# A change to a kernel

A Trainium2 kernel in raw Bass for eight cores. Each change is traced through the code before it is run; then its result is given, and at the end why.

## The inputs

From the reference program:

~~~python
kernel_name = 'mk_adj_preln_d1_adj_r2_325dd4'
~~~

The reference program's inputs, by name, type and shape, before any split over the cores:

~~~text
x: float32 [128, 120, 512]
adj: float32 [120, 120]
L0_gnn_W1: float32 [512, 128]
L0_gnn_b1: float32 [128]
L0_gnn_W2: float32 [128, 512]
L0_gnn_b2: float32 [512]
L0_gnn_g_w: float32 [128, 120]
L0_gnn_g_b: float32 [128]
L0_gnn_th_w: float32 [128, 120]
L0_gnn_th_b: float32 [128]
L0_gnn_ph_w: float32 [128, 120]
L0_gnn_ph_b: float32 [128]
L0_gnn_wo_w: float32 [120, 128]
L0_gnn_wo_b: float32 [120]
L0_gnn_bn_gamma: float32 [120]
L0_gnn_bn_beta: float32 [120]
L0_gnn_bn_mean: float32 [120]
L0_gnn_bn_var: float32 [120]
~~~

## The kernel

This version passes the check below. Parts that the changes do not touch are left out, as marked.

~~~python
from contextlib import ExitStack
import numpy as np
import concourse.bass as bass
from concourse import mybir
from concourse.alu_op_type import AluOpType as ALU
F32, F32R = mybir.dt.float32, mybir.dt.float32r
ACT = mybir.ActivationFunctionType
AX = mybir.AxisListType.X
P = 128
N, D, HID, CORES = 120, 512, 128, 8
BATCH = 128 // CORES
N1 = N + 1
DC = D // P
HALF = D // 2
STEPS = N - 2
# ... lines 16 to 24 stand in the diff
REFINE, LEAF_REFINE = (1, 3), 2
RUN = 15
RUNS = N // RUN
EPS = 2.0 ** -24
LN_EPS = 1e-5
BN_EPS = 1e-5
def shape_constants():
    p = np.arange(P)[:, None]
    n = np.arange(N)[None, :]
    parts = {
# ... lines 35 to 37 left out
        "last": np.broadcast_to(p == N - 1, (P, P)),
        "index": np.broadcast_to(n, (P, N)),
        "row": p,
        "frac": np.broadcast_to(np.arange(1, TRIED_MOST + 1)[None, :], (P, TRIED_MOST)),
# ... lines 42 to 52 left out
        self.engine, self.sem, self.n = engine, sem, 0
    def mark(self, ins):
        self.n += 1
        ins.then_inc(self.sem, 1)
    def wait(self, back=0):
        if self.n > back:
            self.engine.wait_ge(self.sem, self.n - back)
    def link(self, ins):
        self.mark(ins)
        self.wait()
# ... lines 63 to 66 left out
def gnn_block(nc, x, adj, W1, b1, W2, b2, g_w, g_b, th_w, th_b, ph_w, ph_b, wo_w, wo_b,
              bn_gamma, bn_beta, bn_mean, bn_var, consts, out):
    _, at = shape_constants()
    with ExitStack() as ctx:
        def sb(name, *shape):
            return ctx.enter_context(nc.sbuf_tensor(name, list(shape), F32))
        def sbr(name, *shape):
            return ctx.enter_context(nc.sbuf_tensor(name, list(shape), F32R))
        def sem(name):
            return ctx.enter_context(nc.semaphore(name))
        bank = [ctx.enter_context(nc.psum_tensor(f"bank{i}", [P, 512], F32)) for i in range(8)]
# ... lines 78 to 104 left out
        LQ = sb("LQ", P, 2 * N)
        F = sb("F", P, 3 * (STEPS + 2) + 1)
        RXS = sb("RXS", P, 2, N)
        RPS = sb("RPS", P, 2, N)
        yv = sb("yv", P, STEPS)
        sq = sb("sq", P, STEPS)
        SG = sb("SG", P, STEPS)
        SB = sb("SB", P, STEPS)
        v1 = sb("v1", P, STEPS)
        rv = sb("rv", P, STEPS)
        nw = sb("nw", P, STEPS)
# ... lines 116 to 122 stand in the diff
        q2 = sb("q2", P, STEPS)
        k2 = sb("k2", P, STEPS)
        qg = sb("qg", P, STEPS)
        TR = sb("TR", 1, 2 * N + 1)
        T = sb("T", P, 2 * N + 1)
        QT = sb("QT", P, N)
        V = sb("V", P, STEPS)
        VL = sb("VL", P, STEPS)
        dg = sb("dg", P, 4)
        PW = sb("PW", P, 2, STEPS)
# ... lines 133 to 138 left out
        lf = sb("lf", 1, 512)
        LR = sb("LR", 1, 2 * LEAF + 1)
        REC = sb("REC", 1, SWEEPS + 2, 32)
        RS = sb("RS", P, 32)
        RW = sb("RW", 1, 6, SWEEPS + 1)
        nF = sb("nF", 1, SWEEPS)
        PO = sb("PO", P, 2, SWEEPS)
        PB = sb("PB", P, 3, SWEEPS + 1)
        PK = sb("PK", P, 6, SWEEPS + 1)
# ... lines 148 to 163 left out
        PP = sb("PP", P, RUN + 1, 2 * RUNS)
        rP = sb("rP", P, RUN + 1, 2 * RUNS)
# ... lines 166 to 211 left out
        s_setv = sem("setup_on_dve")
        s_bn = sem("batch_norm_ready")
        s_w1 = sem("first_weights_scaled")
        s_x = sem("x_ready")
        s_dx = sem("x_dots")
        s_sq = sem("norm_ready")
        s_ax = sem("x_products")
        s_y = sem("y_ready")
        s_dy = sem("y_dots")
        s_rr = sem("pivot_dot")
# ... lines 222 to 228 stand in the diff
        s_pg = sem("p_ready")
        s_qg = sem("q_ready")
        s_row = sem("update_rows")
        s_xrow = sem("update_x_rows")
        s_rx = sem("x_rows_copied")
        s_Aq = sem("matrix_half_updated")
        s_A = sem("matrix_updated")
        s_end = sem("first_entry")
        s_T = sem("tridiagonal_row_ready_and_spread")
        s_V = sem("reflectors_ready")
        s_G = sem("reflector_dots")
        s_L = sem("reflector_factor_ready")
        s_pw = sem("power_product")
        s_pc = sem("power_copied")
        s_Q = sem("transform_ready")
        s_lw = sem("leaf_square_ready")
# ... lines 245 to 250 stand in the diff
        s_lb = sem("leaf_entry_ready")
        s_lt = sem("leaf_row_ready_and_spread")
        s_rd = sem("sweeps_done")
        s_rec = sem("sweeps_turned")
        s_lp = sem("sweeps_joined_on_dve")
        s_lq = sem("sweeps_joined_on_pe")
        s_tb = sem("leaf_results_turned_and_spread")
        s_lam = sem("largest_eigenvalue_spread")
        s_ind = sem("shifts_compared")
        s_cs = sem("shifts_counted")
# ... lines 261 to 298 left out
        s_pt = sem("probs_upper_ready")
        s_ptl = sem("probs_lower_ready")
        s_fa = sem("out_in_final_sum")
        s_fin = sem("final_product")
        s_res = sem("result_ready")
        s_xr = [sem("residual_loaded_0"), sem("residual_loaded_1")]
        s_st = [sem("stored_0"), sem("stored_1")]
        WEIGHTS = 16
        POOL0 = 4
# ... lines 308 to 314 stand in the diff
            sp.dma_start(C[:, :], consts).then_inc(s_adj, 16)
            for i, v in enumerate((bn_gamma, bn_beta, bn_mean, bn_var, wo_b)):
                sp.dma_start(bn[0:N, i:i + 1], column(v, N)).then_inc(s_w, 16)
            sp.dma_start(b1_col[:, :], column(b1, HID)).then_inc(s_w, 16)
            for t, w, b in ((gwb, g_w, g_b), (thb, th_w, th_b), (phb, ph_w, ph_b)):
                sp.dma_start(t[:, 0:N], w).then_inc(s_w, 16)
                sp.dma_start(t[:, N:N1], column(b, HID)).then_inc(s_w, 16)
            sp.dma_start(wo_sb[0:N, :], wo_w).then_inc(s_w, 16)
            sp.dma_start(w1_sb[:, :, :], W1.rearrange("(c p) h -> p c h", p=P)).then_inc(s_w, 16)
# ... lines 324 to 335 left out
            sp.dma_start(RS[0:SWEEPS, :], REC[0:1, 1:SWEEPS + 1, :]).then_inc(s_rec, 16)
# ... lines 337 to 353 left out
        def _(dve):
# ... lines 355 to 367 left out
            for zeros in (TR[:, :], XB[:, :, :], LR[:, :], REC[:, :, :], RW[:, :, :], PK[:, :, :], lf[:, :], SB[:, :], F[:, :]):
# ... lines 369 to 371 left out
            unit = F[:, 2:2 + 3 * (STEPS + 1)].rearrange("p (k g) -> p k g", g=3)[0:N, :, 0]
# ... lines 373 to 390 left out
            A1 = LQ[0:N, 0:N]
            ch.link(STT(out=A1, in0=A1, scalar=0.5, in1=ident[0:N, 0:N], op0=ALU.mult, op1=ALU.subtract))
            ch.wait()
            dve.tensor_copy(F[0:N - 1, 3:4], A1[0:N - 1, N - 1:N]).then_inc(s_x, 1)
            DX, AX_ = bank[3], bank[7]
            y1, xy, r11 = bank[4][:, 0:STEPS], bank[4][:, 128:128 + STEPS], bank[5][:, 0:STEPS]
            def x_(k, n):
                return F[0:n, 3 * k + 3:3 * k + 4]
# ... lines 399 to 403 left out
            def by_shift(v, n, tried):
                return v.unsqueeze(2).broadcast_to([P, n, tried])
            def by_row(v, n, tried):
                return v.unsqueeze(1).broadcast_to([P, n, tried])
            def bisect(call, n, a, e, an):
# ... lines 409 to 425 left out
                def counts(tried):
                    Q, r0, r1 = shifted(Qs, n, tried), rq[:, 0, 0:tried], rq[:, 1, 0:tried]
                    ch.link(TT(Q, by_shift(a, n, tried), by_row(sg[:, 0:tried], n, tried), ALU.subtract))
                    for i in range(1, h):
# ... lines 430 to 434 left out
                        ch.mark(dve.reciprocal(r0, Q[:, i - 1, :]))
                        if pair:
                            if i > 1:
                                ch.wait(back=1)
                            ch.mark(dve.reciprocal(r1, Q[:, j + 1, :]))
# ... lines 440 to 447 left out
                    ch.link(dve.reciprocal(r1, Q[:, h, :]))
                    ch.link(STT(out=Q[:, h - 1, :], in0=r1, scalar=nE2[:, h:h + 1],
                                in1=Q[:, h - 1, :], op0=ALU.mult, op1=ALU.add))
                    ch.link(TS(Q, Q, 0.0, None, ALU.is_lt))
# ... lines 452 to 480 left out
            def round_whole(n, a):
# ... lines 482 to 491 left out
                for i in range(1, n):
                    j = n - 1 - i
                    ch.wait(back=1)
                    ch.mark(dve.reciprocal(r0, Q[:, i - 1, :]))
                    ch.wait(back=1)
                    ch.mark(dve.reciprocal(r1, B[:, j + 1, :]))
# ... lines 498 to 504 left out
                ch.link(TS(K_, Q, 0.0, None, ALU.is_lt))
# ... lines 506 to 520 left out
                ch.mark(dve.reciprocal(ev[:, 4, 0:n - 1], dn[:, 0:n - 1]))
                ch.mark(dve.reciprocal(ev[:, 3, 1:n], up[:, 1:n]))
# ... lines 523 to 531 left out
            def factors(a):
                ch.mark(TS(DD[:, 0, :], a, lam, None, ALU.subtract))
                ch.mark(TS(DD[:, 1, :], a[:, ::-1], lam, None, ALU.subtract))
                def at_(t, i):
                    return t.rearrange("p g (b i) -> p (g b) i", i=RUN)[:, :, i].unsqueeze(2).broadcast_to([P, 2 * RUNS, 2])
# ... lines 537 to 546 left out
                    ch.mark(TT(ZZ[:, i + 2, :, :], zt[:, :, :], zs_[:, i % 2, :, :], ALU.add))
                ch.wait()
                ends = ZZ[:, RUN:RUN + 2, :, :].rearrange("p i (g b) v -> p i g b v", g=2)
                ch.link(dve.reciprocal(rr[:, :], ends[:, 0, :, 0, 0]))
                ch.link(STT(out=RR[:, :, 1], in0=rr[:, :], scalar=1e30, in1=ends[:, 1, :, 0, 0], op0=ALU.min, op1=ALU.mult))
                for b in range(1, RUNS - 1):
                    ch.link(TT(ry[:, 0, :, :], ends[:, :, :, b, 0], RR[:, :, b].unsqueeze(1).broadcast_to([P, 2, 2]), ALU.mult))
                    ch.link(TT(ry[:, 1, :, :], ry[:, 0, :, :], ends[:, :, :, b, 1], ALU.add))
                    ch.link(dve.reciprocal(rr[:, :], ry[:, 1, 0, :]))
                    ch.link(STT(out=RR[:, :, b + 1], in0=rr[:, :], scalar=1e30, in1=ry[:, 1, 1, :], op0=ALU.min, op1=ALU.mult))
# ... lines 557 to 563 stand in the diff
                    return v.rearrange("p (b i) -> p b i", i=RUN)
                up, dn, ru, rd = (ev[:, i, 0:N] for i in range(1, 5))
                for g, q, r in ((0, dn, rd), (1, up[:, ::-1], ru[:, ::-1])):
                    ch.mark(STT(out=run_view(q), in0=side(rP, g, 0), scalar=1e25, in1=side(PP, g, 1), op0=ALU.min, op1=ALU.mult))
                    ch.mark(STT(out=run_view(r), in0=side(rP, g, 1), scalar=1e25, in1=side(PP, g, 0), op0=ALU.min, op1=ALU.mult))
            def twisted(n, e, an, refine, al, ends_too):
                _, up, dn, ru, rd, z = (ev[:, i, 0:n] for i in range(6))
                ch.wait()
                gam, oh2 = ev[:, 6, 0:n], ev[:, 7, 0:n]
                cum = ev[:, 6, 1:n + 1]
                gs, yt, yb, Pd, Pu = (XB[:, i, 0:n] for i in range(5))
                FD, FU = XB[:, 5, 1:n + 1], XB[:, 6, 0:n]
                if ends_too:
                    ch.mark(dve.reciprocal(rd[:, n - 1:n], dn[:, n - 1:n]))
                    ch.mark(dve.reciprocal(ru[:, 0:1], up[:, 0:1]))
                ch.link(TT(gam, dn, up, ALU.add))
                ch.link(TT(gs, gam, al, ALU.subtract))
                ch.link(absolute(gam, gs))
                ch.link(dve.tensor_reduce(t0, gam, AX, ALU.min))
                ch.link(TS(oh2, gam, t0, None, ALU.is_le))
# ... lines 584 to 624 left out
                    ch.wait(back=1)
                    ch.mark(TT(new, up, gs, ALU.subtract))
                    ch.wait()
                    ch.link(TT(new, new, dn, ALU.add))
                al = ev[:, 0, 0:n]
                ch.mark(TT(al, z, z, ALU.mult))
                ch.mark(dve.tensor_tensor_reduce(gs, z, zs[1], 1.0, 0.0, ALU.mult, ALU.add, bi[:, 11:12]))
                ch.wait(back=1)
                ch.link(dve.tensor_reduce(t0, al, AX, ALU.add))
                ch.mark(TT(t1, t1, bi[:, 11:12], ALU.mult))
# ... lines 635 to 644 stand in the diff
            def wide(v):
                return v.broadcast_to([1, LEAF])
            def o_(s):
                return REC[:, s + 1, 0:LEAF]
            def L_(s):
                return REC[:, s + 1, 16:16 + LEAF]
            done_at = {}
            def did(name, ins):
                lc.mark(ins)
                done_at[name] = lc.n
# ... lines 655 to 661 stand in the diff
                    did("S", dot2(L, S, Lk, X2, init=1e-37))
# ... lines 663 to 694 stand in the diff
                    after("e2")
                    did("rE", dve.reciprocal(rE, e2))
                elif name == "dlt":
                    after("t3", "rE")
                    STT(out=dlt, in0=t3, scalar=0.5, in1=rE, op0=ALU.mult, op1=ALU.mult).then_inc(s_lw, 1)
                elif name == "den":
                    dve.wait_ge(s_lr, s + 1)
                    did("den", STT(out=den, in0=root, scalar=sd, in1=dlt, op0=ALU.mult, op1=ALU.add))
                elif name == "rden":
                    after("den")
                    did("rden", dve.reciprocal(rden, den))
                elif name == "ns":
                    after("rden")
                    STT(out=ns, in0=rden, scalar=e2, in1=dp, op0=ALU.mult, op1=ALU.subtract).then_inc(s_ns, 1)
                elif name == "o":
                    dve.wait_ge(s_ns, s + 1)
                    did("o", TS(o, o_was, ns, 1e-8, ALU.add, ALU.add))
                elif name == "o2":
                    after("o")
                    did("o2", TT(o2, o, o, ALU.mult))
                elif name == "rc2":
                    after("o2")
# ... lines 717 to 737 stand in the diff
                for name in SCHEDULE[half_][i].split():
                    t = s - 1 if name in LATE and half_ == 0 else s
                    if 0 <= t < SWEEPS and k >= LEAF_AT:
                        leaf_step(name, t)
            def leaf_begin():
                ROW = LR[0:1, :]
                ch.mark(TT(ROW[:, 1:LEAF], SB[0:1, 0:LEAF - 1], SB[0:1, 0:LEAF - 1], ALU.mult))
                ch.mark(dve.tensor_copy(ROW[:, LEAF + 1:2 * LEAF + 1], SG[0:1, 0:LEAF]))
                ch.wait(back=1)
                ch.link(TT(ROW[:, 1:LEAF], ROW[:, 1:LEAF], xy[0:1, 0:LEAF - 1], ALU.mult))
# ... lines 748 to 761 left out
                ch.link(dve.reciprocal(t1, t0))
# ... lines 763 to 765 left out
                ch.link(dve.tensor_copy(lf[:, 0:48].rearrange("o (g i) -> o g i", g=3)[:, :, 0:LEAF],
                                        bank[2][0:1, 64:112].rearrange("o (g i) -> o g i", g=3)[:, :, 0:LEAF]))
                ch.link(dve.tensor_reduce(lmin, LAM, AX, ALU.min))
                ch.mark(dve.tensor_copy(base, lmin))
                ch.link(TS(LAM, LAM, lmin, None, ALU.subtract))
# ... lines 771 to 773 left out
                did("S", dve.tensor_reduce(S, L0, AX, ALU.add))
            lc = Chain(dve, s_leaf)
            for k in range(STEPS):
                m = N - 1 - k
                c, n = slice(k, k + 1), m - 1
                if k == LEAF_AT:
                    leaf_begin()
                leaf_part(k, 0)
                dve.wait_ge(s_sq, k + 1)
                ch.mark(TS(sgh[0:m], DX[0:m, 2:3], 0.0, 0.5, ALU.is_lt, ALU.subtract))
# ... lines 784 to 786 left out
                if k > 0:
                    ch.mark(STT(out=av[0:m], in0=x_(k - 1, m), scalar=DX[0:m, 1:2], in1=AX_[0:m, 0:1],
                                op0=ALU.mult, op1=ALU.subtract, reverse1=True))
# ... lines 790 to 792 left out
                ch.mark(STT(out=SG[0:m, c], in0=sq[0:m, c], scalar=1e-9, in1=sgh[0:m], op0=ALU.max, op1=ALU.mult))
                leaf_part(k, 1)
                if k > 0:
                    ch.wait(back=1)
                    STT(out=yv[0:m, c], in0=qg[0:m, k - 1:k], scalar=DX[0:m, 0:1], in1=av[0:m],
                        op0=ALU.mult, op1=ALU.subtract, reverse1=True).then_inc(s_y, 1)
# ... lines 799 to 801 left out
                ch.mark(TT(v1[0:m, c], DX[0:m, 2:3], SG[0:m, c], ALU.subtract))
                dve.reciprocal(SB[0:m, c], SG[0:m, c]).then_inc(s_sb, 1)
                leaf_part(k, 2)
                ch.wait()
                dve.reciprocal(rv[0:m, c], v1[0:m, c]).then_inc(s_rv, 1)
                leaf_part(k, 3)
                dve.wait_ge(s_sb, k + 1)
                dve.wait_ge(s_y, k + 1)
                ch.mark(TT(um[0:m], yv[0:m, c], SB[0:m, c], ALU.mult))
                dve.wait_ge(s_rv, k + 1)
                leaf_part(k, 4)
# ... lines 813 to 815 left out
                ch.mark(TT(dm[0:n], cols[0:n, c] if k > 0 else A1[0:n, n:n + 1], um[0:n], ALU.subtract))
                leaf_part(k, 5)
                dve.wait_ge(s_dy, k + 1)
                ch.mark(STT(out=nw[0:m, c], in0=SB[0:m, c], scalar=xy[0:m, c], in1=y1[0:m, c],
                            op0=ALU.mult, op1=ALU.subtract))
                ch.wait(back=1)
                TT(F[0:n, 3 * k + 4:3 * k + 5], dm[0:n], rv[0:n, c], ALU.mult).then_inc(s_pg, 1)
                leaf_part(k, 6)
                ch.wait()
                dve.wait_ge(s_xms, k + 1)
                STT(out=x_(k + 1, n), in0=xms[0:n, c], scalar=nw[0:n, c], in1=um[0:n],
# ... lines 827 to 843 stand in the diff
                leaf_part(k, 11)
            lc.wait()
            dve.memset(RW[:, 2:6, :], 0.0).then_inc(s_rd, 1)
            a, e = T[:, 0:N], T[:, N:2 * N]
            ch.mark(dve.tensor_copy(TR[0:1, N + 1:N + 1 + STEPS], SG[0:1, :]))
            ch.mark(TT(TR[0:1, 1:1 + STEPS], SB[0:1, :], SB[0:1, :], ALU.mult))
            ch.mark(dve.tensor_copy(TR[0:1, 2 * N - 1:2 * N], x_(STEPS, 1)))
            dve.wait_ge(s_A, STEPS)
            ch.mark(dve.tensor_copy(TR[0:1, N - 1:N], A1[0:1, 0:1]))
# ... lines 853 to 857 left out
            X = F[:, 3:3 + 3 * STEPS].rearrange("p (k g) -> p k g", g=3)[0:N, :, 0]
            ch.mark(TT(V[0:N, :], X, SB[0:N, :], ALU.mult))
# ... lines 860 to 867 left out
            ch.link(dve.reciprocal(dg[0:STEPS, 1:2], dg[0:STEPS, 0:1]))
# ... lines 869 to 887 left out
            negative = rP.rearrange("p i b -> p (i b)")[:, 0:N]
            ch.wait()
            ch.mark(TS(negative, ev[:, 2, 0:N], 0.0, None, ALU.is_lt))
# ... lines 891 to 906 left out
            rows_ = RW[:, :, 0:SWEEPS]
            fr, act_, aa = rows_[:, 0], rows_[:, 3], rows_[:, 2]
            lc.mark(dve.tensor_tensor_scan(RW[:, 4, 0:SWEEPS], fr, fr, 0.0, ALU.add, ALU.bypass))
# ... lines 910 to 915 left out
            lc.mark(TS(act_, rows_[:, 4], LEAF - 2.5, None, ALU.is_lt))
# ... lines 917 to 920 left out
            inA, E, zA, zB, c_, aE7, dA, dB, ndef, sg7, rz, thr = (sgn[:, 16 + 7 * i:23 + 7 * i] for i in range(12))
# ... lines 922 to 929 left out
            lc.mark(dve.tensor_copy(PO[0:LEAF, :, :], bank[5][0:LEAF, 0:128].rearrange("p (g s) -> p g s", g=2)[:, :, 0:SWEEPS]))
            ch.wait()
            ch.mark(absolute(aE7, E))
            lc.mark(dve.tensor_copy(PB[0:LEAF, :, 0:SWEEPS],
                                    bank[6][0:LEAF, 0:3 * (SWEEPS + 1)].rearrange("p (g s) -> p g s", g=3)[:, :, 0:SWEEPS]))
            ch.mark(TS(c_, E, 0.0, 2.0, ALU.is_ge, ALU.mult))
            oT, LT_ = PO[0:LEAF, 0, :], PO[0:LEAF, 1, :]
            thrB, aaB, actB = (PB[0:LEAF, i, 0:SWEEPS] for i in range(3))
            keep, fac, neg, oW = (PK[0:LEAF, i, 0:SWEEPS] for i in range(4))
            latest, Wx = PK[0:LEAF, 4, :], PK[0:LEAF, 5, :]
            lc.wait()
            lc.mark(TT(keep, LT_, thrB, ALU.is_lt))
            ch.wait()
            ch.mark(TS(c_, c_, -1.0, None, ALU.add))
            lc.mark(TT(fac, oT, oT, ALU.mult))
            ch.wait()
            ch.mark(TT(c_, c_, zc[:, 1:8, 0], ALU.mult))
            lc.mark(dve.tensor_tensor_scan(latest[:, 0:SWEEPS][:, ::-1], aaB[:, ::-1], aaB[:, ::-1], 0.0, ALU.max, ALU.max))
            lc.wait()
            lc.mark(STT(out=keep, in0=actB, scalar=0.5, in1=keep, op0=ALU.is_lt, op1=ALU.max))
            ch.wait()
            ch.mark(TT(c_, c_, zc[:, 0:7, LEAF - 1], ALU.add))
# ... lines 952 to 954 left out
            lc.mark(STT(out=neg, in0=latest[:, 1:SWEEPS + 1], scalar=-1.0, in1=aaB, op0=ALU.add, op1=ALU.mult))
# ... lines 956 to 966 left out
            SEG = SWEEPS // 4
# ... lines 968 to 974 left out
            ch.mark(dve.reciprocal(dA, dA))
            dve.wait_ge(s_lq, 2)
            lc.mark(dve.reciprocal(PC[0:LEAF, 4:5], bank[5][0:LEAF, 128:129]))
# ... lines 978 to 980 left out
            ch.mark(dve.reciprocal(dB, dB))
# ... lines 982 to 991 left out
            lc.mark(dve.reciprocal(PC[0:LEAF, 4:5], bank[5][0:LEAF, 128:129]))
# ... lines 993 to 1008 left out
            lc.mark(dve.reciprocal(PC[0:LEAF, 4:5], bank[5][0:LEAF, 128:129]))
# ... lines 1010 to 1014 left out
            ch.mark(absolute(zB, c_))
# ... lines 1016 to 1024 left out
            lc.mark(dve.reciprocal(PC[0:LEAF, 4:5], bank[5][0:LEAF, 128:129]))
            dve.wait_ge(s_setup, 2)
            ch.wait()
            ch.mark(dve.reciprocal(rz[:, 0:1], bi[:, 7:8]))
# ... lines 1029 to 1033 left out
            lc.mark(dve.tensor_copy(PC[0:LEAF, 0:1], Wx[:, SWEEPS:SWEEPS + 1]))
            ch.wait()
            ch.mark(TS(zA, zA, rz[:, 0:1], 2.0 ** 0.5, ALU.mult, ALU.mult))
            lc.mark(TT(oW, oT, Wx[:, 0:SWEEPS], ALU.mult))
# ... lines 1038 to 1041 left out
            ch.mark(TS(thr[:, 0:1], bank[7][:, 0:1], 8.0 * EPS, None, ALU.mult))
            dve.wait_ge(s_lq, 6)
            W, MSK, cs, keep_, c, cL, q, o, oh = (lf[:, 16 + 16 * i:16 + 16 * i + LEAF] for i in range(9))
            (S, SW, Lmax, rSW, dp, e2u, e2, A1, d_l, d_m, dd, Gs, sgnS, fac1, nz, bneg, nneg, Ls) = (
                lf[:, 420 + i:421 + i] for i in range(18))
            fac, base = fac1, lf[:, 440:441]
            lc.mark(dve.tensor_copy(lf[:, 16:64].rearrange("o (g i) -> o g i", g=3)[:, :, 0:LEAF],
                                    bank[3][0:1, 64:112].rearrange("o (g i) -> o g i", g=3)[:, :, 0:LEAF]))
            ch.wait()
            ch.mark(TS(ndef, zA, thr[:, 0:1], None, ALU.is_gt))
            WG = RW[:, 4, 0:SWEEPS]
            lc.mark(dve.tensor_copy(WG, bank[3][0:1, 0:SWEEPS]))
            ch.mark(TS(sg7, c_, 0.0, -2.0, ALU.is_ge, ALU.mult))
            lc.wait()
            lc.mark(dve.tensor_tensor_reduce(RW[:, 5, 0:SWEEPS], WG, PK[0:1, 2, 0:SWEEPS], -1.0, 0.0, ALU.mult, ALU.add, Gs))
# ... lines 1057 to 1069 left out
            lc.mark(dve.tensor_tensor_scan(RW[:, 5, 0:SWEEPS], WG, WG, 1.0, ALU.mult, ALU.bypass))
            ch.mark(TS(nD, ndef, -1.0, 1.0, ALU.mult, ALU.add))
            sgnS = RW[:, 5, SWEEPS - 1:SWEEPS]
# ... lines 1073 to 1079 left out
            lc.mark(dve.tensor_reduce(Lmax, Wk, AX, ALU.max))
# ... lines 1081 to 1083 left out
            lc.mark(dve.reciprocal(rSW, SW))
            ch.wait()
            ch.mark(TT(reach[:, 1:2], d1[:, 0:1], inA[:, 3:4], ALU.mult))
            lc.mark(STT(out=oh, in0=Wk, scalar=Lmax, in1=LAM, op0=ALU.is_ge, op1=ALU.mult))
# ... lines 1088 to 1092 left out
            lc.mark(dve.tensor_reduce(base, oh, AX, ALU.max))
            lc.wait()
            lc.mark(TS(o, LAM, base, None, ALU.subtract))
# ... lines 1096 to 1098 left out
            lc.mark(dot(A1, o, Wk))
            ch.mark(TT(reach[:, 2:3], d1[:, 0:1], nA[:, 1:2], ALU.mult))
            lc.wait()
            lc.mark(TS(dp, A1, rSW, None, ALU.mult))
# ... lines 1103 to 1105 left out
            lc.mark(TS(c, o, dp, None, ALU.subtract))
            ch.wait()
            ch.mark(TT(reach[:, 4:5], d1[:, 0:1], inA[:, 5:6], ALU.mult))
            lc.mark(TS(d_l, dp, base, None, ALU.add))
            lc.wait()
            lc.mark(TT(cL, c, Wk, ALU.mult))
            ch.mark(TT(reach[:, 6:7], d1[:, 0:1], nA[:, 5:6], ALU.mult))
            lc.mark(TT(d_m, Ls, d_l, ALU.subtract))
# ... lines 1114 to 1116 left out
            lc.mark(dot2(q, e2u, cL, c))
# ... lines 1118 to 1120 left out
            lc.mark(TS(e2, e2u, rSW, None, ALU.mult))
            ch.wait()
            ch.mark(dve.tensor_reduce(t0, sg7, AX, ALU.add))
            lc.mark(TT(bneg, d_l, d_m, ALU.is_ge))
            lc.mark(TS(d_m, d_m, lmin, None, ALU.add))
            ch.wait()
            ch.mark(TS(c_[:, 0:1], z[:, 0:1], 0.0, 2.0, ALU.is_ge, ALU.mult))
            lc.mark(TS(d_l, d_l, lmin, None, ALU.add))
            ch.mark(TT(c_[:, 1:2], reach[:, 0:1], nD[:, 0:1], ALU.mult))
            lc.wait()
            lc.mark(STT(out=dd, in0=d_m, scalar=EPS * EPS, in1=d_l, op0=ALU.mult, op1=ALU.mult))
            ch.wait()
            ch.mark(TS(c_[:, 0:1], c_[:, 0:1], -1.0, None, ALU.add))
            lc.wait()
            lc.mark(absolute(dd, dd))
            ch.mark(TT(c_[:, 1:2], c_[:, 1:2], inA[:, 0:1], ALU.mult))
            lc.wait()
            lc.mark(TT(nz, e2, dd, ALU.is_gt))
            lc.mark(TS(cs, cs, 0.0, None, ALU.is_lt))
# ... lines 1140 to 1148 left out
            lc.mark(TS(fac, nneg, 0.0, 2.0, ALU.is_ge, ALU.mult))
# ... lines 1150 to 1156 left out
            dve.tensor_tensor(lf[:, 500:501], sgnS, fac, ALU.mult).then_inc(s_setv, 1)
# ... lines 1158 to 1161 left out
            ch.link(TT(c_[0:N, 0:1], c_[0:N, 0:1], sgn[0:N, 120:121], ALU.mult))
            ch.link(TT(c_[0:N, 0:1], c_[0:N, 0:1], c_[0:N, 1:2], ALU.mult))
            ch.link(TT(t0[0:N], t0[0:N], c_[0:N, 0:1], ALU.add))
# ... lines 1165 to 1215 left out
            def sums(b, par):
                dve.wait_ge(s_exp, DC * (b + 1))
                dve.reciprocal(rsum[:, par, :], ssum[:, par, :]).then_inc(s_rs, 1)
# ... lines 1219 to 1253 left out
        def _(act):
            RX = bank[6], bank[1]
            def p_term(k):
                n = N - 2 - k
                if k >= 2:
                    act.wait_ge(s_A, k - 1)
                act.wait_ge(s_row, k + 1)
                act.activation(RPS[0:n, k % 2, 0:n], bank[0][0:n, 0:n], ACT.Copy,
                               scale=F[0:n, 3 * k + 3:3 * k + 4]).then_inc(s_rx, 1)
            def x_term(k):
                n = N - 2 - k
                act.wait_ge(s_qg, k + 1)
                act.wait_ge(s_xrow, k + 1)
                act.activation(RXS[0:n, k % 2, 0:n], RX[k % 2][0:n, 0:n], ACT.Copy,
# ... lines 1268 to 1274 stand in the diff
            def leaf_root(s):
                act.wait_ge(s_lw, s + 1)
                act.activation(root, dlt, ACT.Sqrt, scale=dlt, bias=e2).then_inc(s_lr, 1)
# ... lines 1278 to 1284 stand in the diff
                act.wait_ge(s_dx, k + 1)
# ... lines 1286 to 1299 stand in the diff
            x_term(STEPS - 1)
            act.wait_ge(s_V, 1)
            act.wait_ge(s_pw, 1)
            act.activation(VT[0:STEPS, :], bank[6][0:STEPS, 0:N][:, ::-1], ACT.Copy)
            act.activation(WT[0:STEPS, :], bank[6][0:STEPS, 0:N], ACT.Copy).then_inc(s_pc, 1)
            act.wait_ge(s_pw, 2)
            act.activation(PT[0:STEPS, 0, :], bank[2][0:STEPS, 128:128 + STEPS], ACT.Copy).then_inc(s_pc, 1)
            for j in range(FACTORS):
                act.wait_ge(s_pw, j + 3)
                if j < FACTORS - 1:
                    act.activation(WT[0:STEPS, :], bank[6][0:STEPS, 0:N], ACT.Copy)
                    act.activation(PW[0:STEPS, 1 - j % 2, :], bank[2][0:STEPS, 0:STEPS], ACT.Copy)
                    act.activation(PT[0:STEPS, 1 - j % 2, :], bank[2][0:STEPS, 128:128 + STEPS],
                                   ACT.Copy).then_inc(s_pc, 1)
                else:
                    act.activation(WT[0:STEPS, :], bank[6][0:STEPS, 0:N][:, ::-1], ACT.Copy,
                                   scale=dg[0:STEPS, 2:3]).then_inc(s_pc, 1)
            act.wait_ge(s_pw, FACTORS + 3)
            act.activation(QT[0:N, :], bank[5][0:N, 0:N], ACT.Copy).then_inc(s_Q, 1)
            def row_sum(b, par):
# ... lines 1320 to 1322 left out
                act.activation(scr[0:N, :], xin[0:N, par, :], ACT.Copy,
# ... lines 1324 to 1335 left out
            def keep_relu_t(b, par):
# ... lines 1337 to 1339 left out
                act.activation(rlT[:, par, :, :], bank[7][:, 0:DC * N].rearrange("p (c n) -> p c n", c=DC),
                               ACT.Copy).then_inc(s_yev, 1)
            def keep_first(b, par):
                act.wait_ge(s_ymm, b + 1)
                act.wait_ge(s_yrstd, b + 1)
                act.activation(Y[0:N, b * HID:(b + 1) * HID], bank[1][0:N, 0:HID], ACT.Copy,
                               scale=st[0:N, par, 5:6]).then_inc(s_act, 1)
# ... lines 1347 to 1358 left out
            act.activation(fw[0:N1, 0:2, :], bank[3][0:N1, 0:2 * HID].rearrange("p (g h) -> p g h", g=2), ACT.Copy)
            act.activation(fwH[0:N1, 0:2, :], bank[3][0:N1, 0:2 * HID].rearrange("p (g h) -> p g h", g=2), ACT.Copy)
            act.activation(b2_all[:, :], bank[4][:, :], ACT.Copy)
            act.activation(w2H[:, :], w2_sb[:, :], ACT.Copy)
            act.wait_ge(s_bn, 4)
            act.activation(woS[0:N, :], wo_sb[0:N, :], ACT.Copy, scale=bnw[0:N, 1:2])
            act.activation(id1[0:N, 0:N], ident[0:N, 0:N], ACT.Copy)
            act.activation(id1[0:N, N:N1], bnw[0:N, 3:4], ACT.Identity, scale=bnw[0:N, 1:2],
# ... lines 1367 to 1370 left out
            act.activation(Yt[0:N, :], bank[1][0:N, 0:N], ACT.Copy).then_inc(s_ur, 1)
            act.wait_ge(s_ur, 3)
            act.activation(UR[0:N, :], bank[2][0:N, 0:N], ACT.Copy).then_inc(s_ur, 1)
# ... lines 1374 to 1379 left out
            def stage1b(b, par):
# ... lines 1381 to 1383 left out
                act.activation(psiH[0:N1, par, :], bank[2][0:N1, 0:HALF], ACT.Copy).then_inc(s_ps, 1)
# ... lines 1385 to 1387 left out
                act.activation(gTH[:, par, :, :], bank[3][:, 0:2 * N].rearrange("p (m n) -> p m n", m=2),
                               ACT.Copy).then_inc(s_gt, 1)
# ... lines 1390 to 1399 left out
            def stage2(b, par):
                if b >= 1:
                    act.wait_ge(s_fin, b)
                for m in range(2):
                    act.wait_ge(s_ptmm, 2 * b + m + 1)
                    act.activation(prH[:, m, :], bank[6 + m][:, :], ACT.Copy).then_inc(s_pt, 1)
# ... lines 1406 to 1419 left out
        def _(pool):
            pool.memset(bi[:, 8:9], -0.5).then_inc(s_pool, 1)
            pool.memset(bi[:, 9:10], -1.0 / D).then_inc(s_pool, 1)
            pool.memset(bi[:, 10:11], D * LN_EPS).then_inc(s_pool, 1)
            pool.memset(bi[:, 13:14], BN_EPS).then_inc(s_pool, 1)
            pool.wait_ge(s_pool, POOL0)
            pool.wait_ge(s_setv, 1)
            pool.tensor_tensor(col[0:N, 7:8], col[0:N, 3:4], bi[0:N, 8:9], ALU.pow).then_inc(s_setup, 1)
            A1 = LQ[0:N, 0:N]
# ... lines 1429 to 1442 stand in the diff
                    pool.wait_ge(s_ax, k + 2)
                pool.tensor_tensor(A1[r, r], A1[r, r], RPS[r, par, r], ALU.subtract).then_inc(s_Aq, 1)
                if k + 1 < STEPS:
                    pool.wait_ge(s_colp, k + 1)
                pool.wait_ge(s_rx, 2 * k + 2)
                if k + 1 < STEPS:
                    pool.tensor_tensor(cols[0:n, k + 1:k + 2], colp[0:n, k + 1:k + 2], RXS[0:n, par, n - 1:n],
                                       ALU.subtract).then_inc(s_col, 1)
# ... lines 1451 to 1476 stand in the diff
                               ALU.mult).then_inc(s_w1, 1)
            def ln(b, par):
                pool.wait_ge(s_ysum, b + 1)
                if b >= 2:
                    pool.wait_ge(s_ysq, b - 1)
                pool.tensor_tensor(st[0:N, par, 1:2], st[0:N, par, 0:1], bi[0:N, 9:10],
                                   ALU.mult).then_inc(s_ymean, 1)
                pool.wait_ge(s_ysq, b + 1)
                pool.tensor_tensor(st[0:N, par, 3:4], st[0:N, par, 2:3], bi[0:N, 10:11],
# ... lines 1486 to 1506 left out
            def normalise(b, par):
# ... lines 1508 to 1510 left out
                for c in range(0, DC, DC // 2):
                    half_ = slice(c, c + DC // 2)
                    pool.tensor_tensor(prn[:, half_, :], pr[:, half_, :],
                                       rsum[:, par, half_].unsqueeze(2).broadcast_to([P, DC // 2, HALF]),
# ... lines 1515 to 1540 left out
        def _(pe):
# ... lines 1542 to 1549 left out
            A1 = LQ[0:N, 0:N]
            def spread(v, n):
                return v.broadcast_to([v.shape[0], n])
# ... lines 1553 to 1565 left out
            def rows(k):
# ... lines 1567 to 1570 left out
                mm(bank[0][0:n, 0:n], spread(F[0:n, 3 * k + 4:3 * k + 5], n), ident[0:n, 0:n], start=True,
                   stop=True).then_inc(s_row, 1)
            def x_rows(k):
# ... lines 1574 to 1576 left out
                mm(RX[k % 2][0:n, 0:n], spread(F[0:n, 3 * k + 3:3 * k + 4], n), ident[0:n, 0:n], start=True,
                   stop=True).then_inc(s_xrow, 1)
            for k in range(STEPS):
                m = N - 1 - k
                x_k = F[0:m, 3 * k + 3:3 * k + 4]
                if k == LEAF_AT:
# ... lines 1583 to 1586 left out
                mm(bank[3][0:m, 0:4], spread(x_k, m), F[0:m, 3 * k:3 * k + 4], start=True, stop=True).then_inc(s_dx, 1)
                if k >= 2:
                    pe.wait_ge(s_A, k - 1)
# ... lines 1590 to 1592 left out
                mm(bank[4][0:m, k:k + 129:128], spread(yv[0:m, k:k + 1], m), F[0:m, 3 * k + 2:3 * k + 4], start=True,
# ... lines 1594 to 1661 left out
            for i in range(2):
                pe.transpose(bank[5][0:LEAF, 64 * i:64 * i + SWEEPS], RS[0:SWEEPS, 16 * i:16 * i + LEAF],
                             ident[0:SWEEPS, 0:SWEEPS])
# ... lines 1665 to 1669 left out
            mm(bank[6][0:LEAF, 0:3 * (SWEEPS + 1)], ones[0:1, 0:LEAF],
               RW[0:1, 1:4, :].rearrange("o g s -> o (g s)"), start=True, stop=True).then_inc(s_lq, 1)
            pe.wait_ge(s_ur, 2)
            mm(bank[2][0:N, 0:N], Yt[0:N, :], QT[0:N, :], start=True, stop=True).then_inc(s_ur, 1)
            for g in range(4):
                pe.wait_ge(s_lp, g + 2)
                mm(bank[5][0:LEAF, 128:129], ones[0:LEAF, 0:LEAF],
                   PK[0:LEAF, 5, (g + 1) * SWEEPS // 4:(g + 1) * SWEEPS // 4 + 1], start=True, stop=True).then_inc(s_lq, 1)
            pe.wait_ge(s_lp, 6)
            mm(bank[3][0:1, 0:SWEEPS], ones[0:LEAF, 0:1], PK[0:LEAF, 3, 0:SWEEPS], start=True, stop=True)
# ... lines 1680 to 1684 left out
            mm(bank[3][0:N, 0:1], ones[0:1, 0:N], lf[0:1, 500:501], start=True, stop=True).then_inc(s_tb, 1)
# ... lines 1686 to 1811 left out
~~~

## The check

Each version is built for the chip and then run in the instruction-level simulator with its race detector on. The run must end, and the outputs must be finite and agree with the reference within bounds. A version can fail by a data race, a semaphore race, a deadlock, NaN or inf, wrong values, a read of memory that it has not written, or a refusal by the build. The simulator fills memory that was never written with NaN and refuses most reads of bytes that still belong to an earlier tile.

## Change 1, to the kernel above

~~~diff
--- before.py
+++ after.py
@@ -16,9 +16,9 @@
 FACTORS = 7
 LEAF = 15
 LEAF_AT = LEAF + 1
-SCHEDULE = (("Lk X2", "S", "rS", "A1", "Ln dp", "", "", "c", "cL c2", "Lmax e2", "t3 rE", "dlt"),
-            ("", "", "", "", "den", "", "", "rden", "ns", "o", "nf f o2", "thr X1 rc2"))
-LATE = ("Lk", "X2")
+SCHEDULE = (("", "rc2", "Lk", "X2", "S", "rS A1", "", "dp", "c", "", "cL", "e2 t3"),
+            ("", "rE", "dlt", "", "Lmax", "", "", "den", "rden", "ns nf", "o", "o2 thr"))
+LATE = ("rc2", "Lk", "X2")
 SWEEPS = 48
 TRIED_FIRST, TRIED, TRIED_LAST = 10, 16, 8
 TRIED_MOST = max(TRIED_FIRST, TRIED, TRIED_LAST)
@@ -116,7 +116,6 @@
         xms = sb("xms", P, STEPS)
         colp = sb("colp", P, STEPS)
         cols = sb("cols", P, STEPS)
-        xsb = sb("xsb", P, STEPS)
         gam = sb("gam", P, STEPS)
         gr = sb("gr", P, STEPS)
         q1 = sb("q1", P, STEPS)
@@ -222,7 +221,8 @@
         s_rv = sem("reciprocals_ready")
         s_sb = sem("norm_reciprocal_ready")
         s_gr = sem("factors_ready")
-        s_xsb = sem("x_over_norm_ready")
+        s_q2 = sem("x_coefficient_sum_ready")
+        s_k2 = sem("x_coefficient_ready")
         s_xms = sem("x_factor_ready")
         s_colp = sem("column_half_updated")
         s_col = sem("column_updated")
@@ -245,6 +245,10 @@
         s_lr = sem("leaf_root_ready")
         s_leaf = sem("leaf_step")
         s_lm = sem("leaf_entry_before_last_ready")
+        s_ln = sem("leaf_normalised")
+        s_lc2 = sem("leaf_squares_ready")
+        s_lf = sem("leaf_far_ready")
+        s_lx = sem("leaf_near_part_ready")
         s_ld = sem("leaf_entries_multiplied")
         s_dp = sem("leaf_mean_ready")
         s_ns = sem("leaf_shift_ready")
@@ -308,7 +312,7 @@
         block = ctx.enter_context(nc.Block())
         def column(v, n):
             return v.rearrange("(n o) -> n o", o=1)
-        t3_done = {}
+        rS_done, c_done, t3_done, nf_done = {}, {}, {}, {}
         @block.sync
         def _(sp):
             sp.dma_start(A0[0:N, :], adj).then_inc(s_adj, 16)
@@ -557,7 +561,8 @@
                 by_run = RR[:, :, :].rearrange("p g b -> p (g b)").unsqueeze(1).broadcast_to([P, RUN + 1, 2 * RUNS])
                 ch.link(TT(PP[:, :, :], ZZ[:, 1:RUN + 2, :, 0], by_run, ALU.mult))
                 ch.link(STT(out=PP[:, :, :], in0=PP[:, :, :], scalar=0.0, in1=ZZ[:, 1:RUN + 2, :, 1], op0=ALU.add, op1=ALU.add))
-                ch.link(dve.reciprocal(rP[:, :, :], PP[:, :, :]))
+                ch.link(TS(rP[:, :, :], PP[:, :, :], 1e-37, None, ALU.add))
+                ch.link(dve.reciprocal(rP[:, :, :], rP[:, :, :]))
                 def side(t, g, lo_):
                     return t[:, lo_:lo_ + RUN, g * RUNS:(g + 1) * RUNS].rearrange("p i b -> p b i")
                 def run_view(v):
@@ -635,10 +640,11 @@
                 ch.mark(dve.reciprocal(bi[:, 12:13], t0))
                 ch.wait()
                 ch.link(STT(out=lam, in0=bi[:, 12:13], scalar=t1, in1=lam, op0=ALU.mult, op1=ALU.add))
-            (S, Lmax, base, A1_, rS, dp, e2, t3, rE, d_l, dlt, sd, d_m, dd, root, den, rden, ns, lmin, e2s) = (
-                lf[:, 400 + i:401 + i] for i in range(20))
-            Ln, c_, cL, c2, o2, rc2, X1, X2, Lk, q1_, q2_, q3_ = (
-                lf[:, 48 + 16 * i:48 + 16 * i + LEAF] for i in range(12))
+            (S, Lmax, base, A1_, rS, dp, e2, t3, rE, d_l, dlt, sd, d_m, dd, root, den, rden, ns, lmin) = (
+                lf[:, 400 + i:401 + i] for i in range(19))
+            Ln, c_, c2, X1, X2, q1_, q2_, q3_ = (
+                lf[:, 48 + 16 * i:48 + 16 * i + LEAF] for i in range(8))
+            cL, o2, rc2, Lk = (bank[2][0:1, 128 + 16 * i:128 + 16 * i + LEAF] for i in range(4))
             LAM, W, L0 = (lf[:, 16 * i:16 * i + LEAF] for i in range(3))
             def dot2(to, acc, a, b, init=0.0):
                 return dve.tensor_tensor_reduce(to, a, b, 1.0, init, ALU.mult, ALU.add, acc)
@@ -655,7 +661,7 @@
             def after(*names):
                 dve.wait_ge(s_leaf, max(done_at[name] for name in names))
             def leaf_step(name, s):
-                nf, f, thr = nF[:, s:s + 1], RW[:, 0, s:s + 1], RW[:, 1, s:s + 1]
+                nf, thr = nF[:, s:s + 1], RW[:, 1, s:s + 1]
                 o, o_was, L = o_(s), o_(s - 1), L_(s)
                 if name == "S" and s > 0:
                     after("X2")
@@ -663,32 +669,30 @@
                 elif name == "rS":
                     after("S")
                     did("rS", dve.reciprocal(rS, S))
+                    rS_done[s] = lc.n
                 elif name == "A1":
                     after("S")
                     did("A1", dot2(q3_, A1_, o_was, L))
                 elif name == "Lmax":
                     after("S")
                     did("Lmax", dve.tensor_reduce(Lmax, L, AX, ALU.max))
-                elif name == "Ln":
-                    after("rS")
-                    did("Ln", TT(Ln, L, wide(rS), ALU.mult))
                 elif name == "dp":
                     after("A1", "rS")
                     TT(dp, A1_, rS, ALU.mult).then_inc(s_dp, 1)
                 elif name == "c":
                     dve.wait_ge(s_dp, s + 1)
                     did("c", TT(c_, o_was, wide(dp), ALU.subtract))
+                    c_done[s] = lc.n
                 elif name == "cL":
-                    after("c", "Ln")
+                    after("c")
+                    dve.wait_ge(s_ln, s + 1)
                     did("cL", TT(cL, c_, Ln, ALU.mult))
-                elif name == "c2":
-                    after("c")
-                    did("c2", TT(c2, c_, c_, ALU.mult))
                 elif name == "e2":
                     after("cL")
                     did("e2", dot2(q1_, e2, cL, c_, init=1e-30))
                 elif name == "t3":
-                    after("cL", "c2")
+                    after("cL")
+                    dve.wait_ge(s_lc2, s + 1)
                     did("t3", dot2(q2_, t3, cL, c2))
                     t3_done[s] = lc.n
                 elif name == "rE":
@@ -717,21 +721,17 @@
                     did("rc2", dve.reciprocal(rc2, o2))
                 elif name == "nf":
                     dve.wait_ge(s_ld, s + 1)
-                    did("nf", TT(nf, dd, e2s, ALU.is_lt))
-                elif name == "f":
-                    dve.wait_ge(s_ld, s + 1)
-                    did("f", TT(f, dd, e2s, ALU.is_ge))
+                    did("nf", STT(out=nf, in0=dd, scalar=EPS ** 2, in1=e2, op0=ALU.mult, op1=ALU.is_lt))
+                    nf_done[s] = lc.n
                 elif name == "thr":
                     after("nf", "Lmax")
                     did("thr", TS(thr, nf, 1e30, Lmax, ALU.mult, ALU.add))
-                elif name == "X1":
-                    after("f")
-                    did("X1", TT(X1, c2, wide(f), ALU.mult))
                 elif name == "Lk":
                     after("thr")
                     did("Lk", STT(out=Lk, in0=L, scalar=thr, in1=Ln, op0=ALU.is_lt, op1=ALU.mult))
                 elif name == "X2":
-                    after("rc2", "X1", "nf")
+                    after("rc2", "nf")
+                    dve.wait_ge(s_lx, s + 1)
                     did("X2", STT(out=X2, in0=rc2, scalar=nf, in1=X1, op0=ALU.mult, op1=ALU.add))
             def leaf_part(k, i):
                 s, half_ = divmod(k - LEAF_AT, 2)
@@ -827,17 +827,24 @@
                     op0=ALU.mult, op1=ALU.add).then_inc(s_x, 1)
                 leaf_part(k, 7)
                 dve.wait_ge(s_rr, k + 1)
-                ch.mark(STT(out=q1[0:m, c], in0=SG[0:m, c], scalar=r11[0:m, c], in1=y1[0:m, c],
-                            op0=ALU.mult, op1=ALU.subtract))
-                leaf_part(k, 8)
-                ch.wait()
-                ch.mark(TT(q2[0:m, c], q1[0:m, c], nw[0:m, c], ALU.add))
-                leaf_part(k, 9)
-                ch.wait()
-                dve.wait_ge(s_gr, 2 * k + 2)
-                ch.mark(STT(out=k2[0:m, c], in0=q2[0:m, c], scalar=-1.0, in1=gr[0:m, c], op0=ALU.mult, op1=ALU.mult))
-                leaf_part(k, 10)
-                ch.wait()
+                if k >= LEAF_AT:
+                    ch.mark(STT(out=q1[0:m, c], in0=SG[0:m, c], scalar=r11[0:m, c], in1=y1[0:m, c],
+                                op0=ALU.mult, op1=ALU.subtract, reverse1=True))
+                    leaf_part(k, 8)
+                    ch.wait()
+                    TT(q2[0:m, c], q1[0:m, c], nw[0:m, c], ALU.subtract).then_inc(s_q2, 1)
+                    leaf_part(k, 9)
+                    leaf_part(k, 10)
+                    dve.wait_ge(s_k2, k - LEAF_AT + 1)
+                else:
+                    ch.mark(STT(out=q1[0:m, c], in0=SG[0:m, c], scalar=r11[0:m, c], in1=y1[0:m, c],
+                                op0=ALU.mult, op1=ALU.subtract))
+                    ch.wait()
+                    ch.mark(TT(q2[0:m, c], q1[0:m, c], nw[0:m, c], ALU.add))
+                    ch.wait()
+                    dve.wait_ge(s_gr, 2 * k + 2)
+                    ch.mark(STT(out=k2[0:m, c], in0=q2[0:m, c], scalar=-1.0, in1=gr[0:m, c], op0=ALU.mult, op1=ALU.mult))
+                    ch.wait()
                 dve.wait_ge(s_pg, k + 1)
                 STT(out=qg[0:n, c], in0=x_(k, n), scalar=k2[0:n, c], in1=F[0:n, 3 * k + 4:3 * k + 5],
                     op0=ALU.mult, op1=ALU.add).then_inc(s_qg, 1)
@@ -1268,7 +1275,10 @@
                                scale=qg[0:n, k:k + 1]).then_inc(s_rx, 1)
             def scalar(i):
                 return lf[:, 400 + i:401 + i]
-            dp, e2, t3, d_l, dlt, sd, d_m, dd, root, e2s = (scalar(i) for i in (5, 6, 7, 9, 10, 11, 12, 13, 14, 19))
+            rS, e2, t3, d_l, dlt, sd, d_m, dd, root = (scalar(i) for i in (4, 6, 7, 9, 10, 11, 12, 13, 14))
+            def leaf_normal(s):
+                act.wait_ge(s_leaf, rS_done[s])
+                act.activation(lf[:, 48:48 + LEAF], REC[:, s + 1, 16:16 + LEAF], ACT.Copy, scale=rS).then_inc(s_ln, 1)
             def leaf_sign(s):
                 act.wait_ge(s_leaf, t3_done[s])
                 act.activation(sd, t3, ACT.Sign, bias=tiny[0:1])
@@ -1278,7 +1288,6 @@
             def leaf_entries(s):
                 act.wait_ge(s_lb, 2 * s + 1)
                 act.activation(d_m, dlt, ACT.Identity, scale=2.0, bias=d_l).then_inc(s_lm, 1)
-                act.activation(e2s, e2, ACT.Copy, scale=EPS ** -2)
                 act.wait_ge(s_lm, s + 1)
                 act.activation(dd, d_m, ACT.Abs, scale=d_l).then_inc(s_ld, 1)
             for k in range(STEPS):
@@ -1286,14 +1295,14 @@
                 act.activation(sq[0:N - 1 - k, k:k + 1], bank[3][0:N - 1 - k, 3:4], ACT.Sqrt,
                                scale=4.0).then_inc(s_sq, 1)
                 s, half_ = divmod(k - LEAF_AT, 2)
-                turned = 0 <= s < SWEEPS and half_ == 1
                 if k >= 1:
                     p_term(k - 1)
-                if turned:
-                    leaf_sign(s)
                 if k >= 1:
                     x_term(k - 1)
-                if turned:
+                if 0 <= s < SWEEPS and half_ == 0:
+                    leaf_normal(s)
+                if 0 <= s < SWEEPS and half_ == 1:
+                    leaf_sign(s)
                     leaf_root(s)
                     leaf_entries(s)
             p_term(STEPS - 1)
@@ -1429,14 +1438,16 @@
             def x_factor(k):
                 m, c = N - 1 - k, slice(k, k + 1)
                 pool.wait_ge(s_sb, k + 1)
-                pool.tensor_tensor(xsb[0:m, c], SB[0:m, c], F[0:m, 3 * k + 3:3 * k + 4], ALU.mult).then_inc(s_xsb, 1)
-                pool.wait_ge(s_xsb, k + 1)
                 pool.wait_ge(s_rv, k + 1)
-                pool.tensor_tensor(xms[0:m, c], xsb[0:m, c], rv[0:m, c], ALU.mult).then_inc(s_xms, 1)
+                pool.tensor_tensor(gam[0:m, c], SB[0:m, c], rv[0:m, c], ALU.mult).then_inc(s_gr, 1)
+                pool.wait_ge(s_gr, 2 * k + 1)
+                pool.tensor_tensor(xms[0:m, c], gam[0:m, c], F[0:m, 3 * k + 3:3 * k + 4], ALU.mult).then_inc(s_xms, 1)
             def update(k):
                 n, par = N - 2 - k, k % 2
                 r = slice(0, n - 1 if k + 1 < STEPS else n)
                 pool.wait_ge(s_rx, 2 * k + 1)
+                if k >= 1:
+                    pool.wait_ge(s_A, k)
                 if k + 1 < STEPS:
                     pool.tensor_tensor(colp[0:n, k + 1:k + 2], A1[0:n, n - 1:n], RPS[0:n, par, n - 1:n],
                                        ALU.subtract).then_inc(s_colp, 1)
@@ -1451,26 +1462,38 @@
                     x_factor(k + 1)
                 pool.wait_ge(s_Aq, k + 1)
                 pool.tensor_tensor(A1[r, r], A1[r, r], RXS[r, par, r], ALU.subtract).then_inc(s_A, 1)
+            base, dp, d_l, ns = (lf[:, 400 + i:401 + i] for i in (2, 5, 9, 17))
+            c_, c2, X1 = (lf[:, 48 + 16 * i:48 + 16 * i + LEAF] for i in (1, 2, 3))
+            def near_part(s):
+                far = RW[:, 0, s:s + 1]
+                pool.wait_ge(s_leaf, nf_done[s])
+                pool.tensor_scalar(far, nF[:, s:s + 1], -1.0, 1.0, ALU.mult, ALU.add).then_inc(s_lf, 1)
+                pool.wait_ge(s_lf, s + 1)
+                pool.tensor_tensor(X1, c2, far.broadcast_to([1, LEAF]), ALU.mult).then_inc(s_lx, 1)
             x_factor(0)
             for k in range(STEPS):
                 c = slice(k, k + 1)
                 m = N - 1 - k
+                if 0 <= k - 2 - LEAF_AT < 2 * SWEEPS and (k - LEAF_AT) % 2 == 0:
+                    near_part((k - 2 - LEAF_AT) // 2)
                 if k >= 1:
                     update(k - 1)
-                pool.wait_ge(s_sb, k + 1)
-                pool.wait_ge(s_rv, k + 1)
-                pool.tensor_tensor(gam[0:m, c], SB[0:m, c], rv[0:m, c], ALU.mult).then_inc(s_gr, 1)
-                pool.wait_ge(s_gr, 2 * k + 1)
                 pool.tensor_tensor(gr[0:m, c], gam[0:m, c], rv[0:m, c], ALU.mult).then_inc(s_gr, 1)
+                if k >= LEAF_AT:
+                    pool.wait_ge(s_q2, k - LEAF_AT + 1)
+                    pool.wait_ge(s_gr, 2 * k + 2)
+                    pool.tensor_tensor(k2[0:m, c], q2[0:m, c], gr[0:m, c], ALU.mult).then_inc(s_k2, 1)
                 s, half_ = divmod(k - LEAF_AT, 2)
                 if 0 <= s < SWEEPS and half_ == 0:
                     pool.wait_ge(s_dp, s + 1)
                     pool.wait_ge(s_lb, 2 * s)
-                    pool.tensor_tensor(lf[:, 409:410], lf[:, 405:406], lf[:, 402:403], ALU.add).then_inc(s_lb, 1)
+                    pool.tensor_tensor(d_l, dp, base, ALU.add).then_inc(s_lb, 1)
+                    pool.wait_ge(s_leaf, c_done[s])
+                    pool.tensor_tensor(c2, c_, c_, ALU.mult).then_inc(s_lc2, 1)
                 if 0 <= s < SWEEPS and half_ == 1:
                     pool.wait_ge(s_ns, s + 1)
                     pool.wait_ge(s_lb, 2 * s + 1)
-                    pool.tensor_tensor(lf[:, 402:403], lf[:, 402:403], lf[:, 417:418], ALU.subtract).then_inc(s_lb, 1)
+                    pool.tensor_tensor(base, base, ns, ALU.subtract).then_inc(s_lb, 1)
             update(STEPS - 1)
             pool.wait_ge(s_w, 16 * WEIGHTS)
             pool.tensor_scalar(w1_sb[:, :, :], w1_sb[:, :, :], float(D) ** 0.5, 1.0, ALU.mult,
~~~

### Trace

1. Inventory of the diff.
   - SCHEDULE and LATE: leaf steps reordered; `rc2`, `Lk`, `X2` run for sweep s-1; `Ln`, `c2`, `f`, `X1` leave Vector.
   - `xsb` and `s_xsb` go; `s_q2`, `s_k2`, `s_ln`, `s_lc2`, `s_lf`, `s_lx` arrive.
   - Dictionaries `rS_done`, `c_done`, `nf_done` are added.
   - `rP` gets 1e-37 before its reciprocal.
   - `e2s` goes; `cL`, `o2`, `rc2`, `Lk` move to bank 2, row 0, columns 128 to 190.
   - `leaf_step`: new waits, and `nf` compares `dd*EPS**2` with `e2`.
   - For k >= 16, `q1` and `q2` change sign and `k2` goes to GpSimd.
   - ScalarE: `leaf_normal` is added and `leaf_sign` moves behind `x_term`.
   - GpSimd: `x_factor` makes `gam`, `update` waits on `s_A`, `near_part` makes `far` and `X1`, and `c2` is made there.

2. Schedule bounds. Half 0 of sweep s is k=16+2s. At k=16 the late names get t=-1 and are skipped. At k=18 they run for t=0; at k=112, s=48 and t=47, so they run a last time. `near_part` runs for even k with 0 <= k-18 < 96, thus k=18..112, sweeps 0..47. X2(47) waits for `s_lx` 48, and 48 increments exist. The counts match.

3. Are dictionary entries present when ScalarE and GpSimd code is built? The Vector function is written before both, and `t3_done` is already used this way. `rS_done[s]`, `c_done[s]` and `nf_done[s]` are filled for s=0..47, exactly the indices read.

4. Is each new PSUM operand legal? `cL` is written from two SBUF inputs; `e2` reads `cL` and `c_`; `t3` reads `cL` and `c2`. `o2` is written from `o, o`; `rc2` reads one PSUM tensor. `Lk` reads SBUF only; `X2` has `rc2` in PSUM and `X1` in SBUF; `S` has `Lk` in PSUM and `X2` in SBUF. No instruction has two PSUM tensor inputs, and all four are fp32. GpSimd touches `c_`, `c2`, `X1`, `nF`, `RW`, all SBUF.

5. Does another engine use bank 2 during k=16..112? Printed loop matmuls go to banks 0, 3, 4 and RX (6, 1); Vector's other loop reads include banks 3, 4, 5, 7. `leaf_begin` reads bank 2 columns 64:112 before the sweeps. The printed ScalarE reads of bank 2 follow `s_V` and `s_pw`, and V is made after the Vector loop. TensorE lines 1583-1586 and 1594-1661 are left out, so their banks are not fully visible. The printed lines show no collision.

6. Normalisation. ScalarE waits for `rS_done[s]` and writes lf 48:63 from `REC[:, s+1, 16:31]` times lf 404. Vector index 4 is rS, and `Ln` is i=0, so addresses agree. Old reader Lk(s-1) is part 2, earlier in `s_leaf` than rS at part 5. `cL` waits for `s_ln` s+1, which also protects rS against its next write. For s=0, the initial L copy is presumably in lines 771-773, left out; Vector's `ch.wait()` before `rv` precedes part 5 anyway.

7. `c2` and `X1`. GpSimd waits for `c_done[s]`, reads lf 64, writes lf 80; `t3` waits for `s_lc2` s+1. Can c(s+1) overwrite `c_` early? Vector has passed t3(s), so no. X1(s) waits for `nf_done[s]`, then for `s_lf` before reading `far`; `c2` is complete because t3 preceded nf. X1's old reader X2(s-1) precedes nf(s). c2(s+1) waits for c(s+1), issued after X2(s) waited on `s_lx`. That chain closes the overwrite too.

8. Late chain at k=18: rc2 waits for o2(0), Lk for thr(0), X2 for rc2, nf and `s_lx` 1; S(1) waits for X2, whose count includes Lk. `Ln` still holds sweep 0, since `leaf_normal(1)` waits for rS(1). `Lmax` of sweep s is made in half 1 from L(s), before thr.

9. Values. The old test was dd < e2·2^48; the new one is dd·2^-48 < e2, with e2 starting at 1e-30, so underflow does not flip it. `far` is 1-nf, equal to the old `is_ge` for finite operands. New q1 = y1 - SG·r11 by `reverse1`; q2 = q1 - nw is minus the old q2; times gr it equals the old k2. `xms` is still SB·rv·x in another order. The `rP` addend only moves zero and near-zero divisors, with the clamps at 1e25 still following.

10. `s_gr` counts. `x_factor(0)` gives 1, gr(0) 2, `x_factor(1)` in update(0) 3, gr(1) 4. For k, gam gives 2k+1 and gr gives 2k+2. Could gam(k+1) stand in for an unfinished gr(k)? It needs `s_sb` k+2, and Vector gets there only after waiting 2k+2 (k<16) or after `s_k2`, whose producer waited 2k+2. It cannot. `s_q2` and `s_k2` both start at 1 for k=16 and reach 102 at k=117.

11. Deadlock, half 0, k=16. ScalarE does sq, p and x terms for 15, then waits for rS at part 5. Vector before part 5 needs sq, x products, and GpSimd columns fed by those terms; nothing behind `leaf_normal`. Vector issues dp, c, q2, then cL (`s_ln` only) and waits for k2. GpSimd issues gr, k2, then d_l and c2; Vector waits for `s_lc2` only at part 11, after qg. No cycle appears.

12. Deadlock, half 1, k=17. ScalarE's x_term(16) needs qg(16), already issued. Sign needs t3(16's sweep), root needs dlt at part 2, entries need d_l from the former step. Vector den at part 7 waits for root, nf at part 9 for dd. GpSimd's base update follows k2 and needs ns at part 9, which precedes the k2 wait. At k=18 `near_part` first needs nf from k=17, already issued. Trips up to 112 repeat this.

13. Remaining reuse. `ns` is read by GpSimd before d_l(s+1), since that waits for `s_lb` 2s+2; c2(s+1) follows and t3(s+1) waits for it, before ns(s+1). `dlt` is read by root and d_m, both before `s_ld`, waited by nf. Without `e2s`, ScalarE's only read of `e2` is in root, covered by `s_lr`. The new `update` wait on `s_A` k is met by update(k-1), which gave k. After the loop `RW[:,0]` is read by Vector, covered by X2(47).

14. Weighing. No fault emerges. The riskiest new access is `X2` reading `X1` made on GpSimd, closed by `dve.wait_ge(s_lx, s + 1)`; the remaining doubt is bank 2 in the hidden TensorE lines and the numeric margin. The forecast is a pass.

Verdict before the run: it passes the check (chance of passing: 83 in 100).

### Result

The version passed the check. It also gave the right result on a Trainium2 chip.

## Why change 1 passed

A near version failed with a data race:

~~~text
RaceCondition: Single-core race (core 0)
READ(LQ) without proper synchronization with prior op WRITE(LQ) which is Pool instruction #19, but this READ is only synchronized with Pool instructions through #18.
Prior Instruction I-11356 :  PL TensorTensor wait:S[matrix_half_updated]>=1 out=[dt.float32@LQ_set:[[240, 117], [1, 117]]] in=[dt.float32@LQ_set:[[240, 117], [1, 117]], dt.float32@RXS_set:[[240, 117], [1, 117]]] op=AluOpType.subtract  update:S[matrix_updated]++1
[cut]
~~~

From that version to this one:

~~~diff
--- before.py
+++ after.py
@@ -562,5 +562,6 @@
                 ch.link(TT(PP[:, :, :], ZZ[:, 1:RUN + 2, :, 0], by_run, ALU.mult))
                 ch.link(STT(out=PP[:, :, :], in0=PP[:, :, :], scalar=0.0, in1=ZZ[:, 1:RUN + 2, :, 1], op0=ALU.add, op1=ALU.add))
-                ch.link(dve.reciprocal(rP[:, :, :], PP[:, :, :]))
+                ch.link(TS(rP[:, :, :], PP[:, :, :], 1e-37, None, ALU.add))
+                ch.link(dve.reciprocal(rP[:, :, :], rP[:, :, :]))
                 def side(t, g, lo_):
                     return t[:, lo_:lo_ + RUN, g * RUNS:(g + 1) * RUNS].rearrange("p i b -> p b i")
@@ -1446,4 +1447,6 @@
                 r = slice(0, n - 1 if k + 1 < STEPS else n)
                 pool.wait_ge(s_rx, 2 * k + 1)
+                if k >= 1:
+                    pool.wait_ge(s_A, k)
                 if k + 1 < STEPS:
                     pool.tensor_tensor(colp[0:n, k + 1:k + 2], A1[0:n, n - 1:n], RPS[0:n, par, n - 1:n],
~~~

The easiest place to break was the matrix update on Pool. `update(k)` reads column n-1 of `A1` for `colp`, and the last `A1[r, r]` subtraction of `update(k-1)` wrote that column. `pool.wait_ge(s_rx, 2 * k + 1)` does not order the two: for k >= 2 `p_term(k)` waits only for `s_A` k-1, and for k=1 it does not wait on it at all.

The kernel before the change had `gam` of trip k behind `update(k-1)`, then `pool.wait_ge(s_gr, 2 * k + 1)`. Waiting for that later Pool instruction also covered the write. The change moves `gam` into `x_factor`, which `update` calls before the `s_A` subtraction. After that write only `gr` remains, or `k2` and leaf work at later trips. At the first trips none of them is waited for before the `colp` read.

`if k >= 1: pool.wait_ge(s_A, k)` restores the order. Without it, the near version's message names I-11356, a 117 by 117 subtraction updating `matrix_updated`. That is `update(0)`: n=118 and r stops at 117. The reader is not named; likely it is `colp` of `update(1)`, whose n is 117 and whose column is 116. The rule, that a Pool read needs proper synchronization reaching the Pool write, comes from the message; the GPSIMD page also says consecutive Pool instructions are no barrier between cores.

The trace in hindsight. The forecast was right, but the trace never asked why the new `s_A` wait is there. Step 13 only shows that it is reachable: "is met by update(k-1), which gave k". Step 10 follows the moved `gam` through the `s_gr` counts, yet misses that its old wait had also covered the matrix write. Step 14 picks `X2` reading `X1` as riskiest; the near run points to the `A1` column instead. Steps 5 and 6 rested partly on left-out lines (TensorE's use of bank 2, the first copy of L). The passing check settles both for the simulator, and the right result on the chip settles the values there.

To carry over. When an instruction and the wait on its semaphore are moved ahead of another write on the Pool queue, check which later Pool reads relied on that wait to cover that write, and that a wait which covers that write (one on the write's own semaphore, for example), or an explicit drain, now stands between that write and them.
